# A change to a kernel

A Trainium2 kernel in raw Bass. Each change is traced through the code before it is run; then its result is given, and at the end why.

## The inputs

From the reference program:

~~~python
kernel_name = 'mk_macaron_d1_jaxref_r8_1a96ea'
~~~

The reference program's inputs, by name, type and shape:

~~~text
L0_attn_x: float32 [2, 1024, 128]
L0_attn_W_dkv: float32 [128, 32]
L0_attn_W_uk: float32 [32, 512]
L0_attn_W_uv: float32 [32, 512]
L0_attn_W_dq: float32 [128, 64]
L0_attn_W_uq: float32 [64, 512]
L0_attn_W_qr: float32 [64, 256]
L0_attn_W_kr: float32 [128, 32]
L0_attn_W_out: float32 [512, 128]
L0_attn_idx_wq: float32 [128, 256]
L0_attn_idx_wk: float32 [128, 64]
L0_attn_idx_w: float32 [4]
L0_attn_raw_delta: float32 [16]
L0_ffn_w_qkv: float32 [128, 384]
L0_ffn_w_o: float32 [128, 128]
L0_ffn_g1: float32 [128]
L0_ffn_b1: float32 [128]
L0_ffn_wg: float32 [128, 8]
L0_ffn_w1: float32 [8, 128, 512]
L0_ffn_bb1: float32 [8, 512]
L0_ffn_w2: float32 [8, 512, 128]
L0_ffn_bb2: float32 [8, 128]
L0_ffn_g2: float32 [128]
L0_ffn_b2: float32 [128]
~~~

## The kernel

This version passes the check below. Parts that the changes do not touch are left out, as marked.

~~~python
from contextlib import ExitStack
import numpy as np
import concourse.bass as bass
from concourse import mybir
F32 = mybir.dt.float32
BF16 = mybir.dt.bfloat16
F32R = mybir.dt.float32r
U32 = mybir.dt.uint32
F16 = mybir.dt.float16
ALU = mybir.AluOpType
ACT = mybir.ActivationFunctionType
AX_X = mybir.AxisListType.X
P = 128
B, L, D = 2, 1024, 128
TOK = B * L
NT = TOK // P
TB = L // P
BANK = 512
NG = TOK // BANK
H, HD = 16, 8
PAIRS = B * H // 2
E, F = 8, 512
FC = F // P
FFN_EPS = 1e-5
NEG = -1.0e30
PARTS = 2
STRIP = 32
VW = HD + 1
TILE = 64
PRODS = PARTS * PARTS * HD
MAXROWS = 3
ROWS = PRODS + MAXROWS
RING = 4
NH, DH, DC, DCQ, DR = 8, 64, 32, 64, 32
NIH = 4
LW, KTS = 64, 96
NSEL = KTS - LW
HALF = DR // 2
BT = 16
NB = B * L // BT
GB = BT // 4
PHASES = B * TB // 2
PER = NB // PHASES
GR = 6
OHR = 8
SHIFT = 4
AHEAD = 5
OHPARTS = 3
ROWKV = 2 * DR + DC
ROWG = ROWKV + DC
SCALE2 = float((DH + DR) ** -0.5)
def far_tile(q):
    return q // 4 * TB + 4 + q % 4
def near_tile(q):
    return q // 4 * TB + 3 - q % 4
def place(i):
    q, r = divmod(i, PER)
    far = (r // 2) % 2 == 0
    return q, far, (far_tile if far else near_tile)(q), 2 * (r // 4) + r % 2
def position(d):
    q, k = divmod(d, 8)
    return q * PER + 4 * (k // 2) + k % 2
def chunks(tile, k):
    tt = tile % TB
    return tt + (1 if k >= 4 or tt == 0 else 0)
def onehots():
    units = []
    for i in range(NB):
        q, far, tile, k = place(i)
        if not far:
            units += [(i, c) for c in range(chunks(tile, k))]
    return units
def tile_of(s):
    return (near_tile if s % 2 else far_tile)(s // 2)
def scores_of(s):
    return tile_of(s) % TB * P + LW
def index_units():
    units = []
    for q in range(PHASES):
        base = PER * (q - 1) - SHIFT
        for half in range(2):
            units += [(base - 5 + 2 * half + h // 2, 2 * q, half, h) for h in range(NIH)]
        units += [(base + 4 + h // 2, 2 * q + 1, 0, h) for h in range(NIH)]
        units += [(base + 7, 2 * q, None, None)]
    return sorted(units, key=lambda u: u[0])
def select_steps():
    steps = []
    for q in range(PHASES):
        base = PER * (q - 1) - SHIFT
        steps += [(base - 3, 2 * q, "add0"), (base - 1, 2 * q, "add1")]
        steps += [(base + x // 2, 2 * q, x) for x in range(11)] + [(base + 6, 2 * q, "out")]
        steps += [(base + 6, 2 * q + 1, "add0")]
        steps += [(base + 7 + x // 2, 2 * q + 1, x) for x in range(11)] + [(base + 13, 2 * q + 1, "out")]
    return sorted(steps, key=lambda u: u[0])
ONEHOTS = onehots()
OH_AT = {i: [n for n, u in enumerate(ONEHOTS) if u[0] == i] for i in range(NB)}
INDEX = index_units()
IX_AT = {u[1:]: v for v, u in enumerate(INDEX)}
SCORED = [v for v, u in enumerate(INDEX) if u[2] is not None]
STEPS = select_steps()
QORDER = [1, 3, 4, 6, 0, 2, 5, 7]
QPLACE = [QORDER.index(t) for t in range(TB)]
MSLOTS = 5
# ... lines 104 to 107 left out
UNITS = len(PASS1)
GROUPS = [(0, 1), (2, 3), (4, 5), (6, 7), (8,)]
GROUP_OF = [g for u in range(UNITS) for g, us in enumerate(GROUPS) if u in us]
EARLY = 4
HALFWAY = 5
S_RING = 3
PT_RING = 6
TOTAL = UNITS * PAIRS
def first_block(g, kc):
    return [t >= kc for t in QORDER[4 * g:4 * g + 4]].index(True)
def places(u):
    at, out = 0, []
    for g, kc in PASS2[u]:
        p = first_block(g, kc)
        out.append((g, kc, p, at))
        at += 4 - p
    assert at == 4
    return out
def diagonals(u):
    return [at for g, kc, p, at in places(u) if QORDER[4 * g + p] == kc]
CUT = [u for u in range(UNITS) if diagonals(u)]
VSIZE = (2 * TB - 1) * VW + STRIP
ROW_LOADS = 16 * (2 * 3 + 1)
ARENA = 36992 * 4
def constants():
    f = np.float32
    q, k = np.arange(P)[:, None], np.arange(P)[None, :]
    sel = LW + np.arange(NSEL)[None, :]
    override = sel > q
    sign = np.where(np.arange(P) % DR < HALF, -1.0, 1.0)[:, None]
    c = {"ident": np.eye(P),
         "mask_qk": np.where(k > q, NEG, 0.0),
         "iota8": np.broadcast_to(np.arange(E), (P, E)),
         "nonlocal": np.where(k <= q, 3e38, -3e38),
         "keep": np.where(override, 0.0, 1.0),
         "fill": np.where(override, np.broadcast_to(sel, (P, NSEL)), 0.0),
         "key": np.arange(P)[:, None] + P * np.arange(4)[None, :],
         "swap": np.eye(P)[np.arange(P) ^ HALF],
         "sign": sign}
    return {n: np.ascontiguousarray(v.astype(f)) for n, v in c.items()}
def block_masks():
    g, h, t = (a.reshape(-1, 1) for a in np.meshgrid(np.arange(BT // 4), np.arange(NH), np.arange(4), indexing="ij"))
    k, tok = np.arange(P)[None, :], 4 * g + t
    own = np.where(k // NSEL == t, 0.0, -NEG)
    valid = [(k >= 16 * r + tok + 1) & (k <= 16 * r + tok + LW) for r in range(4)] + [np.broadcast_to(k >= LW, (P, P))]
    return np.ascontiguousarray(np.concatenate([np.concatenate([np.where(v, 0.0, -NEG), own], 1) for v in valid], 1).astype(np.float32))
def rotations():
    theta = (1.0 / np.float32(10000.0) ** (np.float32(2.0) * np.arange(HALF, dtype=np.float32) / np.float32(DR))).astype(np.float32)
    th = np.tile(theta.astype(np.float64), P // HALF)[:, None]
    t = np.arange(L)
    sign = np.where(np.arange(P) % DR < HALF, -1.0, 1.0)[:, None]
    tabs = []
    for pos in (t, np.where(t < LW, t, 2 * t - (LW - 1))):
        a = pos[None, :] * th
        tabs += [np.cos(a), sign * np.sin(a)]
    return np.ascontiguousarray(np.stack(tabs, 1).astype(np.float32))
def const_layout():
    at, off = {}, 0
    for n, v in constants().items():
        at[n] = (off, v.shape[1])
        off += v.shape[1]
    return at, off
def build(nc, ins, const_ap, rot_ap, mask_ap, out):
    at, width = const_layout()
    ffn = {n[7:]: a for n, a in ins.items() if n.startswith("L0_ffn_")}
    attn = {n[8:]: a for n, a in ins.items() if n.startswith("L0_attn_")}
    q_rows = nc.dram_tensor("q_rows", (PAIRS, 2, PARTS, HD, L), F32, kind="Internal").ap()
    k_rows = nc.dram_tensor("k_rows", (PAIRS, 2, HD, PARTS, L), F32, kind="Internal").ap()
    zero_rows = nc.dram_tensor("zero_rows", (MAXROWS, L), F32, kind="Internal").ap()
    wt_rows = nc.dram_tensor("wt_rows", (E, TOK), F32, kind="Internal").ap()
    kv_rows = nc.dram_tensor("kv_rows", (B * L, ROWG), F32, kind="Internal").ap()
    idx_rows = nc.dram_tensor("idx_rows", (PHASES, P * NSEL), F16, kind="Internal").ap()
    with ExitStack() as ctx:
        def sb(name, shape, dt=F32):
            return ctx.enter_context(nc.sbuf_tensor(name, shape, dt))
        def sem(name):
            return ctx.enter_context(nc.semaphore(name))
        twin = [ctx.enter_context(nc.psum_tensor(f"twin{i}", [P, 2 * BANK], F32)) for i in range(4)]
        bank = [twin[i // 2][:, i % 2 * BANK:(i % 2 + 1) * BANK] for i in range(8)]
        const = sb("const", [P, width])
        def cst(name):
            o, n = at[name]
            return const[:, o:o + n]
        ident = cst("ident")
        ident_b = sb("ident_b", [P, P], BF16)
        mask_qk = sb("mask_qk_b", [P, 4, P], BF16)
        X = sb("X", [P, NT, D])
        XN = sb("XN", [P, NT, D])
        XT = sb("XT", [P, TOK])
        ATT = sb("ATT", [P, NT, D])
        ACC = ATT[:, :, :].rearrange("p t d -> p (t d)")
        HN = sb("HN", [P, NT, D])
        stats = sb("stats", [P, NT, 6])
        mv = sb("mv", [P, NT, 2])
        vareps = sb("vareps", [P, NT])
        rstd = sb("rstd", [P, NT])
        neghalf = sb("neghalf", [P, NT])
        w_qkv = sb("w_qkv", [P, 3 * D])
        w_o = sb("w_o", [P, D])
        wg = sb("wg", [P, E])
        gains = sb("gains", [P, 4, D])
# ... lines 209 to 212 left out
        WKV = sb("WKV", [P, 2 * DR + DC])
        WIQ = sb("WIQ", [P, NIH * DH])
        WIK = sb("WIK", [P, 2 * DH])
        WDQ = sb("WDQ", [P, DCQ])
        WQR = sb("WQR", [DCQ, NH * DR])
        AQ = sb("AQ", [DCQ, NH * DC])
        MO = sb("MO", [P, NH * DC // P, D])
        idx_w = sb("idx_w", [P, NIH])
        delta_col = sb("delta_col", [P, 6])
        RT = sb("RT", [P, NSEL])
# ... lines 223 to 232 left out
        IDX = sb("IDX", [P, PHASES, P // 4], U32)
        arena_at = -(-nc.sbuf_base // 32) * 32
        arena = sb("arena", [P, ARENA // 4])
        views = {}
        def view(part, shape, dt=F32, rows=P):
            n = int(np.prod(shape)) * (2 if dt == BF16 else 4) // 4
            off = views.get(part, 0)
# ... lines 240 to 255 left out
        XR = [view("experts", (TOK,), F32R) for part in range(2)]
        W1R = [[view("experts", (F,), F32R) for part in range(2)] for i in range(2)]
        W2R = [[view("experts", (FC, D), F32R) for part in range(2)] for i in range(2)]
        WT = view("experts", (TOK,), rows=E)
        WB = [view("experts", (TOK,)) for i in range(2)]
        YW = [view("experts", (BANK,)) for i in range(2)]
        VA = view("ffn", (PAIRS, 2, TB, VW))
        QB = [view("ffn", (L,), F32R) for i in range(RING)]
        KB = [view("ffn", (L,), F32R) for i in range(RING)]
        VS = [view("ffn", (VSIZE,)) for i in range(RING)]
        OT = view("ffn", (BANK,))
        PT = [view("ffn", (2, BANK)) for i in range(PT_RING)]
# ... lines 268 to 270 left out
        MB = view("ffn", (P,), BF16)
        MT = view("ffn", (P,))
# ... lines 273 to 276 left out
        QALL = view("sel", (NH, TOK))
        OA = QALL[0:DC]
        RAW = QALL.rearrange("p h t -> p (h t)")
        ROT = QALL[:, NH // 2:, L:]
        CQ = QALL[0:DCQ, NH // 2:NH // 2 + 2, 0:L]
        KL = view("sel", (B, LW + L))
        KVS = view("sel", (NT, ROWG))
        KV64 = view("sel", (NT, DC))
        views["sel2"] = views["tab"] = views["sel"]
        QT = [view("sel", (L,)) for i in range(2)]
        TAB = [view("tab", (8, P), BF16) for part in range(OHPARTS)]
        views["oax"] = views["sel"]
        QI = view("sel", (2, TOK))
        OAX = view("oax", (NH * DC // P, TOK))
        KI = view("sel", (TOK,))
        RLS = view("sel", (4, BANK))
        RL = [RLS[:, i, :] for i in range(4)]
        MASKF = RLS.rearrange("p a n -> p (a n)")[:, 0:5 * 2 * P]
        SC = [view("sel", (L,)) for i in range(2)]
        T1 = SC[0]
        WOUT = SC[1][:, 0:4 * D].rearrange("p (j d) -> p j d", d=D)
        UQT = SC[1][:, 4 * D:6 * D].rearrange("p (j d) -> p j d", d=DCQ)
        UKT = SC[1][:, 6 * D:7 * D].rearrange("p (j d) -> p j d", d=DC)
        UVT = SC[1][:, 7 * D:8 * D].rearrange("p (j d) -> p j d", d=DC)
        G = [view("sel", (GB, ROWG)) for i in range(GR)]
# ... lines 302 to 304 left out
        MU, QRD, QRL = ([t[:, i * L:(i + 1) * L] for i in range(2)] for t in (ATTf, HNf, XNf))
        OH = [XNf.bitcast(BF16)[:, i * BANK:(i + 1) * BANK] for i in range(OHR)]
        REST = XNf[:, 0:8 * P].rearrange("p (t n) -> p t n", n=P)
        GTS = [HNf[:, i * BANK:(i + 1) * BANK] for i in range(3)]
        PTS = [ATTf[:, i * 3 * P:(i + 1) * 3 * P] for i in range(2)]
        PB = [ATTf[:, 6 * P + i * 2 * P:6 * P + (i + 1) * 2 * P] for i in range(3)]
        QS = [ATTf[:, 3 * BANK + i * 2 * P:3 * BANK + (i + 1) * 2 * P] for i in range(2)]
        IDXB = XT[:, :].bitcast(F16)
# ... lines 313 to 322 left out
        setup_done, filled, masks_ready = sem("setup_done"), sem("filled"), sem("masks_ready")
# ... lines 324 to 331 left out
        s1_done, max_done, top_ready, mb_ready, mt_done, mt_ready, maxrow_loaded = (sem(n) for n in ("s1_done", "max_done", "top_ready", "mb_ready", "mt_done", "mt_ready", "maxrow_loaded"))
# ... lines 333 to 381 left out
        def sp_maxrows(sp, c, it, buf):
            sp.wait_ge(mt_ready, PAIRS * c + it + 1)
            for s in range(2):
                r, j = TILE * s + PRODS, s * MAXROWS * TB
                sp.dma_start(QB[buf][r:r + MAXROWS, :].bitcast(F32).rearrange("r (t q) -> r t q", q=P),
                             MT[j:j + MAXROWS * TB, :]).then_inc(maxrow_loaded, 16)
        def sp_spill(sp, c, b):
            sp.wait_ge(low_done, 8 * c + 8 // B * (b + 1))
            pairs, t = slice(b * (PAIRS // B), (b + 1) * (PAIRS // B)), slice(b * L, (b + 1) * L)
            for r in range(PARTS):
                sp.dma_start(q_rows[pairs, :, r].rearrange("j s d t -> (j s) d t"), qparts[:, r, t].bitcast(F32)).then_inc(rows_spilled[b], 16)
            sp.dma_start(k_rows[pairs].rearrange("j s d r t -> (j s d) r t"), kparts[:, :, t].bitcast(F32)).then_inc(rows_spilled[b], 16)
        def sp_expert(sp, c, e, buf):
            if not isinstance(e, int):
                sp.wait_ge(split_done, E * c + e - 1)
            w1e = w1_d[e] if isinstance(e, int) else w1_d[bass.ds(e, 1)].rearrange("a d f -> (a d) f")
            w2e = w2_d[e] if isinstance(e, int) else w2_d[bass.ds(e, 1)].rearrange("a p c d -> p (a c) d")
            sp.dma_start(W1[buf], w1e).then_inc(ew_loaded[buf], 16)
            sp.dma_start(W2[buf], w2e).then_inc(ew_loaded[buf], 16)
        def sp_weights(sp, c, e, buf):
            if not isinstance(e, int):
                sp.wait_ge(acc_done, ACC0 + NG * E * c + NG * (e - 1))
            row = wt_rows[e:e + 1] if isinstance(e, int) else wt_rows[bass.ds(e, 1)]
            sp.dma_start(WB[buf], row.rearrange("a t -> (a t)").partition_broadcast(P)).then_inc(wb_loaded[buf], 16)
        def sp_ffn(sp, c):
# ... lines 407 to 410 left out
            if c == 0:
                sp.wait_ge(zeroed, 1)
                sp.dma_start(zero_rows, PT[0][0:MAXROWS, :, :].rearrange("p s n -> p (s n)")).then_inc(zero_stored, 16)
            sp_spill(sp, c, 0)
            sp.wait_ge(zero_stored, 16)
# ... lines 416 to 438 left out
        def sp_sel_loads(sp):
            sp.wait_ge(w_loaded, 16 * 10)
            for dst, src in ((WKV[:, 0:DR], attn["W_kr"]), (WKV[:, DR:DR + HALF], attn["W_kr"][:, HALF:]),
                             (WKV[:, DR + HALF:2 * DR], attn["W_kr"][:, 0:HALF]), (WKV[:, 2 * DR:], attn["W_dkv"]),
                             (WIQ[:, :], attn["idx_wq"]), (WIK[:, 0:DH], attn["idx_wk"]), (WIK[:, DH:], attn["idx_wk"]),
                             (WDQ[:, :], attn["W_dq"]), (WQR[:, :], attn["W_qr"]),
                             (idx_w[:, :], attn["idx_w"].partition_broadcast(P))):
                sp.dma_start(dst, src).then_inc(sel_w_loaded, 16)
            for x in range(P // HALF):
                sp.dma_start(delta_col[x * HALF:(x + 1) * HALF, 0:1], attn["raw_delta"].rearrange("(i a) -> i a", a=1)).then_inc(delta_loaded, 16)
            sp.dma_start(bb1[:, :, :], ffn["bb1"].rearrange("e (f p) -> p e f", p=P), allow_slow_non_contiguous=True).then_inc(bb1_loaded, 16)
        def sp_near(sp, q):
            sp.wait_ge(near_ready, q + 1)
            sp.dma_start(idx_rows[q:q + 1].rearrange("a (p k) -> p (a k)", k=NSEL), bidh[:, q % 2, :]).then_inc(idx_stored, 16)
            sp.wait_ge(idx_stored, 16 * (q + 1))
            if q == 0:
                sp.wait_ge(cq_ready, 4)
            for half in range(2):
                if q:
                    sp.wait_ge(oh_ready, len([i for i, c in ONEHOTS if i < q * PER - PER // 2 * (1 - half)]))
                k = slice(half * 4 * BANK, (half + 1) * 4 * BANK)
                sp.dma_start(IDXB[:, k], idx_rows[q][k].partition_broadcast(P)).then_inc(idxb_loaded[half], 16)
        def sp_moved(sp, q):
            sp.wait_ge(oa_ready, 4 * (q + 1))
            for tile in (far_tile(q), near_tile(q)):
                t = slice(tile * P, (tile + 1) * P)
                for h in range(NH):
                    sp.dma_start(OAX[h % 4 * DC:(h % 4 + 1) * DC, h // 4, t], OA[:, h, t]).then_inc(oa_moved[q // 4], 16)
# ... lines 467 to 506 left out
        def pool_rstd(pool, n):
            for k in range(2):
                h = slice(k * NT // 2, (k + 1) * NT // 2)
                pool.wait_ge(var_ready, 2 * n + k + 1)
                pool.tensor_tensor(rstd[:, h], vareps[:, h], neghalf[:, h], ALU.pow).then_inc(rstd_ready, 1)
# ... lines 512 to 524 left out
        def pool_fill(pool, c):
            pool.memset(VA[:, :, :, :, HD:VW], 1.0)
            if c == 0:
                pool.memset(PT[0][0:MAXROWS, :, :], 0.0).then_inc(zeroed, 1)
            pool.wait_ge(xn_ready, NG * (2 * c + 1))
            pool.memset(MB.bitcast(F32), 0.0)
# ... lines 531 to 539 left out
        def pool_maxrows(pool, c, it):
# ... lines 541 to 546 left out
            if not isinstance(turned_before, int) or turned_before:
                pool.wait_ge(mt_done, turned_before)
            pool.tensor_scalar(parts[0], rowmax[:, :, :], -1.0, None, ALU.mult)
            pool.tensor_scalar(maxrest[:, :, :], rowmax[:, :, :], -1.0, None, ALU.mult)
# ... lines 551 to 569 left out
        def pool_step(pool, c, b, it, buf, left, visit):
            for u in range(HALFWAY, UNITS):
                pool_cut(pool, c, it, buf, u)
            if left >= 1:
                for u in range(HALFWAY):
                    pool_cut(pool, c, it + 1, (buf + 1) % RING, u)
            if left >= 2:
                pool_maxrows(pool, c, it + 2)
# ... lines 578 to 605 left out
        def pe_turn(pe, tile, n, ready, base):
            for g in range(NG):
                pe.wait_ge(ready, base + g + 1)
                for t in range(4):
                    m = pe.transpose(bank[g][:, t * P:(t + 1) * P], tile(4 * g + t), ident)
                m.then_inc(turned, 1)
        def pe_pass1(pe, c, it, buf, u, visit, slot):
            n = PAIRS * c + it
            if u == 0:
                pe.wait_ge(rows_loaded[buf], ROW_LOADS * (PAIRS // RING * c + visit + 1))
            at = 0
            for j, (qt, k0, blocks) in enumerate(PASS1[u]):
                for s in range(2):
                    r = slice(TILE * s, TILE * (s + 1))
                    q = QPLACE[qt]
                    m = pe.matmul(bank[2 * slot + s][:, at * P:(at + blocks) * P], QB[buf][r, q * P:(q + 1) * P],
                                  KB[buf][r, k0 * P:(k0 + blocks) * P], start=(j == 0), stop=True, skip_group_check=True)
                at += blocks
            if PASS1[u][0][0] == PASS1[u][0][1]:
                for s in range(2):
                    m = pe.matmul(bank[2 * slot + s][:, :], ident_b[:, :], mask_qk[:, :, :].rearrange("p a q -> p (a q)"),
                                  start=False, stop=True, skip_group_check=True)
            m.then_inc(s1_done, 1)
        def pe_maxrows(pe, c, it):
            n = PAIRS * c + it
            pe.wait_ge(att_done, ATT0 + n - 1)
            pe.wait_ge(mb_ready, n + 1)
            pe.transpose(bank[7][:, :].bitcast(BF16)[:, 0:P], MB, ident_b[:, :]).then_inc(mt_done, 1)
        def pe_scores(pe, c, it, buf, u, left):
            n = PAIRS * c + it
            m = UNITS * it + u
            if u == 0:
                pe.wait_ge(maxrow_loaded, 32 * n + 32)
            if left >= 2:
                pe.wait_ge(max_done, MAX0 + TOTAL * c + m + UNITS + EARLY - 1)
            else:
                pe.wait_ge(max_done, MAX0 + TOTAL * c + min(m + UNITS + EARLY - 1, TOTAL))
                pe.wait_ge(exp_done, EXP0 + TOTAL * c + m - S_RING + 1)
            slot = 2 * u % S_RING
            for j, (g, kc, p, at) in enumerate(places(u)):
                for s in range(2):
                    r = slice(TILE * s, TILE * (s + 1))
                    x = pe.matmul(bank[2 * slot + s][:, at * P:(at + 4 - p) * P], KB[buf][r, kc * P:(kc + 1) * P],
                                  QB[buf][r, (4 * g + p) * P:(4 * g + 4) * P], start=(j == 0), stop=True, skip_group_check=True)
            x.then_inc(st_done, 1)
        def pe_next(pe, c, it, buf, m, u, visit):
            pe.wait_ge(exp_done, EXP0 + TOTAL * c + m)
            pe_pass1(pe, c, it, buf, u, visit, (2 * ((u + HALFWAY) % UNITS) + 1) % S_RING)
        def pe_values(pe, c, it, buf, group):
# ... lines 655 to 658 left out
                pe.wait_ge(exp_done, EXP0 + UNITS * n + GROUPS[group][-1] + 1)
            pe.wait_ge(cut_done, len(CUT) * n + len([u for u in CUT if u <= GROUPS[group][-1]]))
            for u in GROUPS[group]:
                for g, kc, p, at in places(u):
                    for s in range(2):
                        r = (2 * s + g) * STRIP
                        v = (s * TB + kc) * VW
                        m = pe.matmul(bank[6][r:r + STRIP, p * P:], VS[buf][:, v:v + STRIP],
                                      PT[(UNITS * buf + u) % PT_RING][:, s, at * P:(at + 4 - p) * P], start=(kc == 0), stop=True,
                                      skip_group_check=True)
            m.then_inc(pv_done, 1)
        def pe_outputs(pe, c, it):
            pe.wait_ge(att_done, ATT0 + PAIRS * c + it)
            pe.wait_ge(ot_ready, OT0 + PAIRS * c + it + 1)
            for t in range(4):
                m = pe.transpose(bank[7][:, t * P:(t + 1) * P], OT[:, t * P:(t + 1) * P], ident)
            m.then_inc(o_turned, 1)
        def pe_step(pe, c, b, it, buf, left, visit):
            two, one = (buf + 2) % RING, (buf + 1) % RING
            for u in range(HALFWAY, UNITS):
                pe_scores(pe, c, it, buf, u, left)
                if left >= 2:
                    pe_next(pe, c, it + 2, two, UNITS * it + u, u - HALFWAY, visit + (buf + 2) // RING)
                if u == HALFWAY:
                    pe_values(pe, c, it, buf, 1)
                if u == HALFWAY + 1 and left >= 1:
                    pe_maxrows(pe, c, it + 1)
                if u == HALFWAY + 2:
                    pe_values(pe, c, it, buf, 2)
                if u == HALFWAY + 3:
                    pe_values(pe, c, it, buf, 3)
            if left == 0:
                pe_values(pe, c, it, buf, 4)
                pe_outputs(pe, c, it)
                return
            for u in range(HALFWAY):
                pe_scores(pe, c, it + 1, one, u, left)
                if left >= 2:
                    pe_next(pe, c, it + 2, two, UNITS * (it + 1) + u, u + EARLY, visit + (buf + 2) // RING)
                if u == 0:
                    pe_values(pe, c, it, buf, 4)
                if u == 2:
                    pe_outputs(pe, c, it)
                if u == 4:
                    pe_values(pe, c, it + 1, one, 0)
        def pe_ffn(pe, c):
# ... lines 705 to 720 left out
            for g in range(NG):
# ... lines 722 to 724 left out
                m.then_inc(v_done, 1)
            pe.wait_ge(masks_ready, 1)
            pe.wait_ge(va_ready, NG * (c + 1))
            pe.wait_ge(low_done, 8 * (c + 1))
# ... lines 729 to 759 left out
            for gq in range(NG):
                pe.wait_ge(wt_ready, NG * c + gq + 1)
                pe.matmul(bank[4 + gq][:, :], bb2[:, :], WT[:, gq * BANK:(gq + 1) * BANK], start=True, stop=True).then_inc(b2_done, 1)
            pe.wait_ge(acc0_ready, NG * (c + 1))
            pe.wait_ge(xr2_ready, NG * (c + 1))
# ... lines 765 to 770 left out
        def run_experts(eng, expert, c):
            with eng.Fori(0, E // 2 - 1) as i:
                for k in range(2):
                    expert(eng, c, i * 2 + k, k, i, False)
            for k in range(2):
                expert(eng, c, E - 2 + k, k, E // 2 - 1, k == 1)
        def run_steps(eng, step, c):
            per = PAIRS // B // RING
            for b in range(B):
                n = per - (b == B - 1)
                with eng.Fori(0, n) as i:
                    for k in range(RING):
                        step(eng, c, b, i * RING + b * (PAIRS // B) + k, k, PAIRS, i + b * per)
            for k in range(RING):
                step(eng, c, B - 1, PAIRS - RING + k, k, RING - 1 - k, B * per - 1)
# ... lines 786 to 807 left out
        def pe_sel(pe):
# ... lines 809 to 829 left out
            for n in range(8):
                pe.matmul(bank[n][:, :], WIQ[:, (n % 2) * P:(n % 2 + 1) * P], XT[:, (n // 2) * BANK:(n // 2 + 1) * BANK],
                          start=True, stop=True).then_inc(qi_done, 1)
            for n in range(4):
                pe.wait_ge(qi_ready, n + 1)
                pe.matmul(bank[n][:, :], WIK[:, :], XT[:, n * BANK:(n + 1) * BANK], start=True, stop=True).then_inc(ki_done, 1)
            for q in range(4):
                pe.wait_ge(qi_ready, 5 + q)
# ... lines 838 to 845 left out
            for n in range(4):
                if n >= 2:
                    pe.wait_ge(kv_ready, n - 1)
                pe.matmul(bank[2 + n][0:ROWKV, :], WKV[:, :], XT[:, n * BANK:(n + 1) * BANK], start=True, stop=True).then_inc(kt_done, 1)
            for n in range(4):
                if n < 2:
                    pe.wait_ge(kv_ready, 3 + n)
                else:
                    pe.wait_ge(cq_ready, n - 1)
                pe.matmul(bank[6 + n % 2][0:DCQ, :], WDQ[:, :], XT[:, n * BANK:(n + 1) * BANK], start=True, stop=True).then_inc(cq_done, 1)
            pe_index(pe, INDEX[IX_AT[0, None, None]])
            pe.wait_ge(cq_ready, 4)
# ... lines 858 to 901 left out
        def pe_raw_queries(pe, n):
            g, b = n // B, n % B
            for half in range(2):
                blk = slice(half * BANK, (half + 1) * BANK)
                if n >= 1:
                    pe.wait_ge(qt_ready, 2 * (n - 1) + half + 1)
                pe.matmul(bank[2 + half][:, :], AQ[:, g * P:(g + 1) * P], CQ[:, b, blk], start=True, stop=True).then_inc(qt_done, 1)
                if n >= 1:
                    pe.wait_ge(mu_ready, 2 * (n - 1) + half + 1)
                pe.matmul(bank[6 + half][:, :], WQR[:, g * P:(g + 1) * P], CQ[:, b, blk], start=True, stop=True).then_inc(mu_done, 1)
        def pe_index(pe, unit):
            _, s, half, h = unit
# ... lines 914 to 917 left out
            if half is None:
                pe.wait_ge(far_ready, s // 2 + 1)
                pe.transpose(o[0:NSEL, 0:P], bidf[:, s // 2 % 2, :], ident).then_inc(ix_done, 1)
                return
            tile = tile_of(s)
# ... lines 923 to 925 left out
            pe.matmul(o[:, 0:hi - lo], QI[r, h // 2, tile * P:(tile + 1) * P], KI[r, b * L + lo:b * L + hi],
                      start=True, stop=True).then_inc(ix_done, 1)
        def pe_keys(pe, x):
            q, far, tile, k = place(x)
# ... lines 930 to 945 left out
        def pe_scored(pe, x):
# ... lines 947 to 958 left out
            v = 4 if tile % TB == 0 and k < 4 else k % 4
            pe.matmul(o[:, 0:2 * P], ident_b[:, :], maskb[:, v, :], start=False, stop=True, skip_group_check=True).then_inc(s_done, 1)
        def pe_turned(pe, x):
            q, far, tile, k = place(x)
            pe.wait_ge(pn_ready, x + 1)
            if x >= 1:
                pe.wait_ge(pts_ready, x)
            for part in range(2):
                m = pe.transpose(bank[6][:, part * P:(part + 1) * P], PB[x % 3][:, part * P:(part + 1) * P], ident)
            if not far:
                for g in range(GB):
                    m = pe.transpose(bank[6][:, 2 * P + g * DC:2 * P + (g + 1) * DC],
                                     GTS[x % 3][2 * DR:ROWKV, g * P:(g + 1) * P], ident[2 * DR:ROWKV, 2 * DR:ROWKV])
            m.then_inc(tp_done, 1)
# ... lines 973 to 986 left out
        def act_turn(act, n, gain=None, bias=None):
            for g in range(NG):
                act.wait_ge(turned, NG * n + g + 1)
                dst = XT[:, g * BANK:(g + 1) * BANK]
                if gain is None:
                    m = act.activation(dst, bank[g][:, :], ACT.Copy)
                else:
                    m = act.activation(dst, bank[g][:, :], ACT.Identity, scale=gain, bias=bias)
                m.then_inc(xt_ready, 1)
        def act_exp(act, c, it, buf, u):
            n = PAIRS * c + it
            act.wait_ge(st_done, UNITS * n + u + 1)
            old = u - PT_RING
            act.wait_ge(pv_done, PV0 + len(GROUPS) * (n if old >= 0 else n - 1) + GROUP_OF[old % UNITS] + 1)
            act.activation(PT[(UNITS * buf + u) % PT_RING].rearrange("p s n -> p (s n)"), twin[2 * u % S_RING][:, :], ACT.Exp,
                           scale=float(HD) ** -0.5).then_inc(exp_done, 1)
        def act_maxrow(act, c, it):
            n = PAIRS * c + it
            act.wait_ge(mt_done, n + 1)
            if not isinstance(n, int) or n:
                act.wait_ge(maxrow_loaded, 32 * n)
            act.activation(MT[0:2 * MAXROWS * TB, :], bank[7][:, :].bitcast(BF16)[0:2 * MAXROWS * TB, 0:P], ACT.Copy).then_inc(mt_ready, 1)
        def act_step(act, c, b, it, buf, left, visit):
            n = PAIRS * c + it
            one = (buf + 1) % RING
            for u in range(HALFWAY, UNITS):
                act_exp(act, c, it, buf, u)
                if left >= 1 and u == HALFWAY + 1:
                    act_maxrow(act, c, it + 1)
            if left >= 1:
                for u in range(2):
                    act_exp(act, c, it + 1, one, u)
            act.wait_ge(pv_done, PV0 + len(GROUPS) * (n + 1))
            act.wait_ge(o_turned, OTURN0 + n)
            act.activation(OT[:, :], bank[6][:, :], ACT.Copy).then_inc(ot_ready, 1)
            if left >= 1:
                for u in range(2, HALFWAY):
                    act_exp(act, c, it + 1, one, u)
        def act_ffn(act, c):
            n_turn = (0, 4)[c]
            act_turn(act, n_turn)
            for n in range(8):
                act.wait_ge(qk_done, 8 * c + n + 1)
                b, k = n // 4, n % 4
                t = b * L + k % 2 * BANK
                act.activation((qparts, kparts)[k // 2][:, 0, t:t + BANK], bank[4 + k][:, :], ACT.Copy).then_inc(high_done, 1)
            for g in range(NG):
                act.wait_ge(v_done, NG * c + g + 1)
# ... lines 1035 to 1052 left out
            for gq in range(NG):
                act.wait_ge(w8_turned, NG * c + gq + 1)
                act.activation(WT[:, gq * BANK:(gq + 1) * BANK], bank[gq][0:E, :], ACT.Copy).then_inc(wt_ready, 1)
            for gq in range(NG):
                act.wait_ge(b2_done, NG * c + gq + 1)
                act.activation(ACC[:, gq * BANK:(gq + 1) * BANK], bank[4 + gq][:, :], ACT.Copy).then_inc(acc0_ready, 1)
            run_experts(act, act_expert, c)
        def act_expert(act, c, e, buf, visit, last):
            act.activation(bias1[buf][:, :], bb1[:, :, :].rearrange("p e f -> p (e f)")[:, bass.ds(e * FC, FC)], ACT.Copy)
            act.drain()
            for tb in range(NG):
                u = E * NG * c + e * NG + tb
                act.wait_ge(y_done, Y0 + u - 1)
                for f in range(FC):
                    act.wait_ge(a_done, u * FC + f + 1)
                    act.activation(H1[tb % 2][:, f, :], bank[f][:, :], ACT.Gelu_apprx_tanh, bias=bias1[buf][:, f:f + 1])
                    act.activation(H1R[tb % 2][0][:, f, :], bank[f][:, :], ACT.Gelu_apprx_tanh,
                                   bias=bias1[buf][:, f:f + 1]).then_inc(gelu_done, 1)
        def act_log(act, tensors):
            act.drain()
            for t in tensors:
                act.activation(t, t, ACT.Exp, scale=-1.0)
            act.drain()
            for t in tensors:
                m = act.activation(t, t, ACT.Ln, bias=1.0)
            return m
        def act_sel(act):
            act.wait_ge(delta_loaded, 16 * 8)
            act.activation(delta_col[:, 1:2], delta_col[:, 0:1], ACT.Exp, scale=-1.0).then_inc(sig_ready, 1)
            act.wait_ge(uqk_turned, 1)
            act.activation(UQT.rearrange("p a b -> p (a b)"), bank[4][:, 0:NH // 2 * DCQ], ACT.Copy).then_inc(uqk_ready, 1)
            act.activation(UKT.rearrange("p a b -> p (a b)"), bank[5][:, 0:NH // 2 * DC], ACT.Copy).then_inc(uqk_ready, 1)
            act.activation(UVT.rearrange("p a b -> p (a b)"), bank[5][:, NH // 2 * DC:NH * DC], ACT.Copy).then_inc(uqk_ready, 1)
            act.wait_ge(prep_done, 1)
            for k in range(2):
                act.activation(AQ[:, :].rearrange("p (j s c) -> p s j c", s=2, c=DC)[:, k],
                               bank[6 + k][0:DCQ, 0:NH // 2 * DC].rearrange("p (j c) -> p j c", c=DC), ACT.Copy).then_inc(prep_ready, 1)
            act.activation(MO[:, :, :].rearrange("p a d -> p (a d)"), bank[4][:, 0:NH * DC // P * D], ACT.Copy).then_inc(prep_ready, 1)
            act.wait_ge(ang_ready, 1)
            act.activation(delta_col[:, 3:5], delta_col[:, 1:3], ACT.Sin).then_inc(trig_ready, 1)
            act_turn(act, 3)
            for n in range(8):
                act.wait_ge(qi_done, n + 1)
                act.activation(QI[:, n % 2, (n // 2) * BANK:(n // 2 + 1) * BANK], bank[n][:, :], ACT.Copy).then_inc(qi_ready, 1)
            for q in range(4):
                act.wait_ge(kv_done, q + 1)
# ... lines 1099 to 1106 left out
            for n in range(4):
                act.wait_ge(kt_done, n + 1)
                act.activation(ATTf[0:2 * DR, n * BANK:(n + 1) * BANK], bank[2 + n][0:2 * DR, :], ACT.Abs)
                b, t = n // 2, (n % 2) * BANK
                act.activation(KL[2 * DR:ROWKV, b, LW + t:LW + t + BANK], bank[2 + n][2 * DR:ROWKV, :], ACT.Copy).then_inc(kt_c, 1)
            act_log(act, (ATTf[0:2 * DR, :],)).then_inc(kt_log, 1)
            for n in range(4):
                act.wait_ge(cq_done, n + 1)
                act.activation(CQ[:, n // 2, (n % 2) * BANK:(n % 2 + 1) * BANK], bank[6 + n % 2][0:DCQ, :], ACT.Copy).then_inc(cq_ready, 1)
            act_index(act, INDEX[IX_AT[0, None, None]])
            for n in range(2 * B):
# ... lines 1118 to 1149 left out
        def act_index(act, unit):
# ... lines 1151 to 1154 left out
            if half is None:
                q = s // 2
                src = o[0:NSEL, 0:P].rearrange("p (g t) -> p t g", t=4)
                for t in range(4):
                    m = act.activation(IDX[t * NSEL:(t + 1) * NSEL, q, :], src[:, t, :], ACT.Copy)
                    m.then_inc(ix_out if t == 3 else idx_ready, 1)
                return
            n = min(scores_of(s), (half + 1) * BANK) - half * BANK
# ... lines 1163 to 1170 left out
        def act_queries(act, j):
            _, _, tile, k = place(2 * j)
            t0 = tile * P + k * BT
            if j >= 2:
                act.wait_ge(s_done, 2 * j - 2)
            act.activation(QS[j % 2].rearrange("p (g h t) -> p g h t", h=NH, t=4),
                           QALL[:, :, t0:t0 + 2 * BT].rearrange("p h (g t) -> p g h t", t=4), ACT.Copy).then_inc(qs_ready, 1)
        def act_turned(act, x):
            far = place(x)[1]
            act.wait_ge(tp_done, x + 1)
            if x >= 2:
                act.wait_ge(ob_done, x - 1)
            n = 2 * P if far else 3 * P
            act.activation(PTS[x % 2][:, 0:n], bank[6][:, 0:n], ACT.Copy).then_inc(pts_ready, 1)
        def act_weights(act, x):
            act.wait_ge(min_ready, x + 1)
            if x >= 3:
                act.wait_ge(tp_done, x - 2)
            act.activation(PB[x % 3], bank[2 + x % 2][:, 0:2 * P], ACT.Exp, scale=-1.0, bias=col[:, x % 3:x % 3 + 1],
                           accum_out=total[:, x % 3:x % 3 + 1]).then_inc(pb_ready, 1)
        def act_scaled(act, x):
            act.wait_ge(inverse_ready, x + 1)
            act.activation(PB[x % 3], PB[x % 3], ACT.Identity, scale=inverse[:, x % 3:x % 3 + 1]).then_inc(pn_ready, 1)
        def dve_norm(dve, src, dst, n, done):
            for k, h in enumerate(dve_sums(dve, src)):
                dve.wait_ge(rstd_ready, 2 * n + k + 1)
                for t in h:
                    m = dve.tensor_scalar(dst[:, t, :], src[:, t, :], mv[:, t, 0:1], rstd[:, t:t + 1], ALU.subtract, ALU.mult)
                    if done is not None and t % 4 == 3:
                        m.then_inc(done, 1)
        def dve_sums(dve, src):
            halves = [range(h * NT // 2, (h + 1) * NT // 2) for h in range(2)]
            for h in halves:
                for t in h:
                    dve.bn_stats(stats[:, t, :], src[:, t, :])
                dve.drain()
                for t in h:
                    dve.bn_aggr(mv[:, t, :], stats[:, t, :])
                dve.drain()
                dve.tensor_scalar(vareps[:, h[0]:h[-1] + 1], mv[:, h[0]:h[-1] + 1, 1], FFN_EPS, None, ALU.add).then_inc(var_ready, 1)
            return halves
        def dve_max(dve, c, it, u):
# ... lines 1213 to 1230 left out
        def dve_maxrows(dve, c, it):
            n = PAIRS * c + it
            dve.drain()
            if not isinstance(n, int) or n:
                dve.wait_ge(mb_ready, n)
            dve.tensor_reduce(rowmax[:, :, :].rearrange("p s t -> p (s t)"), partial[:, :, :, :].rearrange("p s t j -> p (s t) j"),
                              AX_X, ALU.max).then_inc(top_ready, 1)
            dve.drain()
        def dve_outputs(dve, c, b, it):
            dve.wait_ge(o_turned, OTURN0 + PAIRS * c + it + 1)
            o = bank[7][:, :].rearrange("p (t s h d) -> p s h t d", t=4, s=2, h=2)
            for s in range(2):
                dve.reciprocal(rsum[:, s, :, :], o[:, s, :, :, HD])
            dve.drain()
            att = ATT[:, :, :].rearrange("p t d -> p (t d)")[:, b * L:(b + 1) * L].rearrange("p (h t d) -> p h t d", h=2, d=D)
            for s in range(2):
                m = dve.tensor_tensor(att[:, :, :, bass.ds((it - b * TB) * (2 * HD) + s * HD, HD)], o[:, s, :, :, 0:HD],
                                      rsum[:, s, :, :].unsqueeze(3).broadcast_to([P, 2, 4, HD]), ALU.mult)
            m.then_inc(att_done, 1)
        def dve_step(dve, c, b, it, buf, left, visit):
            if left >= 2:
                for u in range(UNITS):
                    dve_max(dve, c, it + 2, u)
                dve_maxrows(dve, c, it + 2)
            dve_outputs(dve, c, b, it)
        def dve_split(dve, c, e, buf, visit):
            dve.wait_ge(ew_loaded[buf], 32 * (E // 2 * c + 1 + visit))
            for w, parts in ((W1[buf], W1R[buf]), (W2[buf], W2R[buf])):
                dve.tensor_scalar(parts[0][...], w, 1.0, None, ALU.mult)
            dve.drain()
            for w, parts in ((W1[buf], W1R[buf]), (W2[buf], W2R[buf])):
                m = dve.tensor_tensor(parts[1][...], w, parts[0][...].bitcast(F32), ALU.subtract)
            m.then_inc(split_done, 1)
        def dve_expert(dve, c, e, buf, visit, last):
            for tb in range(NG + 1):
# ... lines 1266 to 1271 left out
                if tb >= 1:
                    t, k = slice((tb - 1) * BANK, tb * BANK), (tb - 1) % 2
                    if tb == 1:
                        dve.wait_ge(wb_loaded[buf], 16 * (E // 2 * c + 1 + visit))
                    dve.wait_ge(y_done, Y0 + u)
                    dve.tensor_tensor(YW[k], bank[4 + k][:, :], WB[buf][:, t], ALU.mult).then_inc(acc_done, 1)
                    dve.drain()
                    m = dve.tensor_tensor(ACC[:, t], ACC[:, t], YW[k], ALU.add)
                    if last and tb == NG:
                        m.then_inc(sum_ready, 1)
                    if tb == 2 and not last:
                        dve_split(dve, c, e + 1, 1 - buf, visit + buf)
        def dve_ffn(dve, c):
            ln = (0, 4)[c]
            dve_norm(dve, X, XN, ln, xn_ready)
            if c == 0:
                dve.wait_ge(const_loaded, 16)
                dve.tensor_copy(ident_b[:, :], ident)
                dve.tensor_copy(mask_qk[:, :, :], cst("mask_qk").unsqueeze(1).broadcast_to([P, 4, P])).then_inc(masks_ready, 1)
            for n in range(8):
                b, k = n // 4, n % 4
                t = slice(b * L + k % 2 * BANK, b * L + (k % 2 + 1) * BANK)
                p = (qparts, kparts)[k // 2]
                dve.wait_ge(high_done, 8 * c + n + 1)
                dve.tensor_tensor(p[:, 1, t], bank[4 + k][:, :], p[:, 0, t].bitcast(F32), ALU.subtract).then_inc(low_done, 1)
            dve.memset(partial[:, :, :, :], -3.0e38)
            dve.drain()
            dve.wait_ge(filled, RING * c + 1)
            for it in range(2):
                for u in range(UNITS):
                    dve_max(dve, c, it, u)
                dve_maxrows(dve, c, it)
            run_steps(dve, dve_step, c)
            dve_split(dve, c, 0, 0, 0)
# ... lines 1306 to 1324 left out
            def per_tile(k):
                return g16[:, k, :].unsqueeze(2).broadcast_to([P, NT, E])
# ... lines 1327 to 1379 left out
        def dve_sel(dve):
# ... lines 1381 to 1442 left out
            for n in range(2 * B):
                halves = [slice(half * BANK, (half + 1) * BANK) for half in range(2)]
                dve.wait_ge(mu_log, n + 1)
                for half in range(2):
                    m = MU[n % 2][:, halves[half]]
                    dve.scalar_tensor_tensor(m, bank[6 + half][:, :], 0.0, m, ALU.max, ALU.add).then_inc(mu_ready, 1)
                dve.drain()
                if n >= 2:
                    dve.wait_ge(q_placed[n % 2], 16 * 16 * (n // 2))
                for k, dst in ((0, QRD[n % 2]), (1, QRL[n % 2])):
# ... lines 1453 to 1457 left out
                    dve.drain()
                    dve.tensor_tensor(dst, dst, T1, ALU.add).then_inc(qr_ready, 1)
                    dve.drain()
            for u in STEPS:
# ... lines 1462 to 1507 left out
        def dve_select(dve, unit):
# ... lines 1509 to 1511 left out
            if step in ("add0", "add1"):
# ... lines 1513 to 1515 left out
                for h in range(1, NIH):
# ... lines 1517 to 1520 left out
                    dve.scalar_tensor_tensor(o, RL[(r - 1) % 4][:, 0:n] if h == 1 else o,
                                             sgp[:, h - 1:h] if h < NIH - 1 else sg[:, h - 1:h], RL[r % 4][:, 0:n],
                                             ALU.mult, ALU.add).then_inc(sc_used, 2 if h == 1 else 1)
                return
            if step == "out":
                f = bidf[:, q % 2, :]
                if s % 2 == 0:
# ... lines 1528 to 1530 left out
                    dve.drain()
                    dve.tensor_scalar(f, f, float(tile // TB * L), None, ALU.add).then_inc(far_ready, 1)
                    return
                fh = bidh[:, q % 2, :]
                if q >= 2:
                    dve.wait_ge(idx_stored, 16 * (q - 1))
                if tile % TB == 0:
# ... lines 1538 to 1540 left out
                    dve.drain()
                    dve.tensor_tensor(fh, near0[:, :], cst("fill"), ALU.add).then_inc(near_ready, 1)
                else:
                    dve.tensor_copy(fh, bidx[:, :]).then_inc(near_ready, 1)
# ... lines 1545 to 1556 left out
        def dve_onehot(dve, x):
            q, far, tile, k = place(x)
            if far:
                return
            dve.wait_ge(idxb_loaded[k // 4], 16 * (q + 1))
            for c, n in enumerate(OH_AT[x]):
                if n >= OHR:
                    dve.wait_ge(gt_done, ONEHOTS[n - OHR][0] + 1)
                dve.tensor_scalar(OH[n % OHR], IDXB[:, k * BANK:(k + 1) * BANK], cst("key")[:, c:c + 1], None, ALU.is_equal)\
                   .then_inc(oh_ready, 1)
        def dve_keys(dve, x):
            dve.wait_ge(gt_done, x + 1)
            if x >= 3:
                dve.wait_ge(tp_done, x - 2)
            dve.tensor_tensor(GTS[x % 3][0:ROWKV].rearrange("p (t j) -> p t j", j=NSEL),
                              bank[4 + x % 2][0:ROWKV, :].rearrange("p (t j) -> p t j", j=NSEL),
                              RT[0:ROWKV, :].unsqueeze(1).broadcast_to([ROWKV, BT, NSEL]), ALU.mult).then_inc(gts_ready, 1)
        def dve_least(dve, x):
            dve.wait_ge(s_done, x + 1)
            if x >= 3:
                dve.wait_ge(pb_ready, x - 2)
            dve.tensor_reduce(col[:, x % 3:x % 3 + 1], bank[2 + x % 2][:, 0:2 * P], AX_X, ALU.min).then_inc(min_ready, 1)
        def dve_inverse(dve, x):
            dve.wait_ge(pb_ready, x + 1)
            dve.reciprocal(inverse[:, x % 3:x % 3 + 1], total[:, x % 3:x % 3 + 1]).then_inc(inverse_ready, 1)
        def dve_attended(dve, j):
            dve.wait_ge(ob_done, 4 * j + 4)
            o = bank[7][j % 4 * DC:(j % 4 + 1) * DC, :]
            for pair in range(2):
                _, _, tile, k = place(4 * j + 2 * pair)
                t0 = tile * P + k * BT
                cols = slice(pair * 2 * P, (pair + 1) * 2 * P)
                m = dve.tensor_copy(OA[:, :, t0:t0 + 2 * BT].rearrange("p h (g t) -> p g h t", t=4),
                                    o[:, cols].rearrange("p (g h t) -> p g h t", h=NH, t=4))
            m.then_inc(oa_ready, 1)
        @block.sync
        def _(sp):
            sp.dma_start(X[:, :, :], attn["x"].rearrange("b (t p) d -> p (b t) d", p=P)).then_inc(x_loaded, 16)
            sp_expert(sp, 0, 0, 0)
            sp_expert(sp, 0, 1, 1)
            sp_sel_loads(sp)
            sp_ffn(sp, 0)
            sp_sel(sp)
            sp_ffn(sp, 1)
            sp.wait_ge(x_ready, 3)
            sp.dma_start(out.rearrange("b (t p) d -> p (b t) d", p=P), X[:, :, :]).then_inc(stored, 16)
            sp.wait_ge(stored, 16)
        @block.gpsimd
        def _(pool):
            pool.memset(neghalf[:, :], -0.5)
            pool.memset(spare[:, 0:1], 0.0).then_inc(setup_done, 1)
            pool.drain()
            pool_ffn(pool, 0)
            pool_sel(pool)
            pool_ffn(pool, 1)
        @block.tensor
        def _(pe):
            pe.wait_ge(const_loaded, 16)
            pe.wait_ge(w_loaded, 16 * 10)
            pe_ffn(pe, 0)
            pe_sel(pe)
            pe_ffn(pe, 1)
        @block.scalar
        def _(act):
# ... lines 1621 to 1627 left out
            act.wait_ge(setup_done, 1)
            act.activation(spare[:, 1:2], spare[:, 0:1], ACT.Copy).then_inc(exp_done, EXP0)
            act.activation(spare[:, 2:3], spare[:, 0:1], ACT.Copy).then_inc(gelu_done, GELU0)
            act_ffn(act, 0)
            act_sel(act)
            act_ffn(act, 1)
        @block.vector
        def _(dve):
            dve.memset(spare[:, 4:5], 0.0).then_inc(pv_done, PV0)
            dve.memset(spare[:, 5:6], 0.0).then_inc(o_turned, OTURN0)
            dve.memset(spare[:, 18:19], 0.0).then_inc(ot_ready, OT0)
            dve.memset(spare[:, 6:7], 0.0).then_inc(att_done, ATT0)
            dve.memset(spare[:, 7:8], 0.0).then_inc(y_done, Y0)
            dve.memset(spare[:, 8:9], 0.0).then_inc(acc_done, ACC0)
            dve.memset(spare[:, 9:10], 0.0).then_inc(max_done, MAX0)
            dve.wait_ge(x_loaded, 16)
            dve_ffn(dve, 0)
            dve_sel(dve)
            dve_ffn(dve, 1)
_INS = ["L0_attn_x", "L0_attn_W_dkv", "L0_attn_W_uk", "L0_attn_W_uv", "L0_attn_W_dq", "L0_attn_W_uq", "L0_attn_W_qr",
# ... lines 1648 to 1650 left out
def kernel(**inputs):
# ... lines 1652 to 1655 left out
    for name in _INS:
        a = np.ascontiguousarray(inputs[name])
        arrays[f"in_{name}"] = a
        aps[name] = nc.dram_tensor(f"in_{name}", a.shape, mybir.dt.from_np(a.dtype), kind="ExternalInput").ap()
    table = np.ascontiguousarray(np.concatenate(list(constants().values()), axis=1))
    arrays["in_constants"] = table
    const_ap = nc.dram_tensor("in_constants", table.shape, F32, kind="ExternalInput").ap()
    out = nc.dram_tensor("out_x", (B, L, D), F32, kind="ExternalOutput").ap()
    turns = rotations()
    arrays["in_rotations"] = turns
    rot_ap = nc.dram_tensor("in_rotations", turns.shape, F32, kind="ExternalInput").ap()
    masks = block_masks()
    arrays["in_masks"] = masks
    mask_ap = nc.dram_tensor("in_masks", masks.shape, F32, kind="ExternalInput").ap()
# ... lines 1670 to 1673 left out
~~~

## The check

Each version is built for the chip and then run in the instruction-level simulator with its race detector on. The run must end, and the outputs must be finite and agree with the reference within bounds. A version can fail by a data race, a semaphore race, a deadlock, NaN or inf, wrong values, a read of memory that it has not written, or a refusal by the build. The simulator fills memory that was never written with NaN and refuses most reads of bytes that still belong to an earlier tile. The race detector takes semaphore waits and drains, with what follows from them, as order. Queue order serves between TensorE's matmuls and transposes, except in the row-tile case below; on another engine it does not order a compute instruction's write after an earlier compute instruction's read, whatever the distance. It also counts as data races, when nothing orders them, two engines on one PSUM bank and 32-partition quadrant, reads included; two matmuls from different row tiles of one tiling mode into one bank and quadrant; and two Pool instructions in which different Q7 cores both read or both write the same 16 partitions, the cores being counted from each operand's start partition. A wait on an engine's compute instruction covers its earlier compute instructions. Most reads of SBUF or PSUM bytes last written under another tensor's name are refused, padding included.

## Change 1, to the kernel above

~~~diff
--- before.py
+++ after.py
@@ -136,7 +136,7 @@
     override = sel > q
     sign = np.where(np.arange(P) % DR < HALF, -1.0, 1.0)[:, None]
     c = {"ident": np.eye(P),
-         "mask_qk": np.where(k > q, NEG, 0.0),
+         "mask_qk": np.where(k[:, 0:TILE] > q % TILE, NEG, 0.0),
          "iota8": np.broadcast_to(np.arange(E), (P, E)),
          "nonlocal": np.where(k <= q, 3e38, -3e38),
          "keep": np.where(override, 0.0, 1.0),
@@ -190,7 +190,8 @@
             return const[:, o:o + n]
         ident = cst("ident")
         ident_b = sb("ident_b", [P, P], BF16)
-        mask_qk = sb("mask_qk_b", [P, 4, P], BF16)
+        mask_steps = sb("mask_steps", [P, 3 * TILE], BF16)
+        half_ident = sb("half_ident", [P, 3 * TILE], BF16)
         X = sb("X", [P, NT, D])
         XN = sb("XN", [P, NT, D])
         XT = sb("XT", [P, TOK])
@@ -622,9 +623,11 @@
                                   KB[buf][r, k0 * P:(k0 + blocks) * P], start=(j == 0), stop=True, skip_group_check=True)
                 at += blocks
             if PASS1[u][0][0] == PASS1[u][0][1]:
-                for s in range(2):
-                    m = pe.matmul(bank[2 * slot + s][:, :], ident_b[:, :], mask_qk[:, :, :].rearrange("p a q -> p (a q)"),
-                                  start=False, stop=True, skip_group_check=True)
+                for h in range(2):
+                    for s in range(2):
+                        r, w = slice(TILE * s, TILE * (s + 1)), slice(TILE * (1 - h), TILE * (3 - h))
+                        m = pe.matmul(bank[2 * slot + s][:, :].rearrange("p (a k) -> p a k", k=P), half_ident[r, w],
+                                      mask_steps[r, w].unsqueeze(1).broadcast_to([TILE, 4, P]), start=False, stop=True, skip_group_check=True)
             m.then_inc(s1_done, 1)
         def pe_maxrows(pe, c, it):
             n = PAIRS * c + it
@@ -1287,7 +1290,12 @@
             if c == 0:
                 dve.wait_ge(const_loaded, 16)
                 dve.tensor_copy(ident_b[:, :], ident)
-                dve.tensor_copy(mask_qk[:, :, :], cst("mask_qk").unsqueeze(1).broadcast_to([P, 4, P])).then_inc(masks_ready, 1)
+                dve.memset(half_ident[:, :], 0.0)
+                dve.memset(mask_steps[:, 0:TILE], 0.0)
+                dve.memset(mask_steps[:, 2 * TILE:], NEG)
+                dve.drain()
+                dve.tensor_tensor(half_ident[:, TILE:2 * TILE], ident[:, 0:TILE], ident[:, TILE:], ALU.add)
+                dve.tensor_copy(mask_steps[:, TILE:2 * TILE], cst("mask_qk")).then_inc(masks_ready, 1)
             for n in range(8):
                 b, k = n // 4, n % 4
                 t = slice(b * L + k % 2 * BANK, b * L + (k % 2 + 1) * BANK)
~~~

### Trace

**Step 1. The hunks.**
- Hunk 1: the constant `mask_qk` shrinks from [128,128] to [128,64], with value NEG where k > q % 64. `width` drops by 64 and later offsets in `const` move.
- Hunk 2: `mask_qk_b` [P,4,P] bf16 is replaced by `mask_steps` and `half_ident`, each [P,192] bf16.
- Hunk 3: in `pe_pass1` two full-height mask matmuls become four 64-row matmuls over (h, s) into `bank[2*slot+s]`. The moving operand has a step-0 dim, the output is viewed as [P,4,P], and `s1_done` rides on the last one.
- Hunk 4: in `dve_ffn`, three memsets, a drain, a `tensor_tensor` and a `tensor_copy` that carries `masks_ready`.

**Step 2. Constant offsets and space.** `k[:, 0:TILE]` is (1,64) and `q % TILE` is (128,1), so the result is (128,64). `const_layout` and the table in `kernel` both come from `constants()`, and `cst` reads offsets from `at`, so the offsets agree. The DMA that loads `const` is in lines left out. SBUF per partition goes from 1024 bytes to 384 + 384 = 768, and `const` loses 256 bytes. The total shrinks. `arena_at` is rounded from `nc.sbuf_base`, so it follows the shift.

**Step 3. Who writes the new tensors?**
- `half_ident`: the memset covers columns 0:192, then the add rewrites 64:128. `dve.drain()` lies between them, so the write-after-write is ordered.
- `mask_steps`: the memsets cover 0:64 (0) and 128:192 (NEG), and the copy covers 64:128. The three ranges are disjoint and fill all 192 columns, so no byte is read unwritten.
- NEG = -1e30 is finite in bf16, which has the fp32 exponent range.
- The add reads `ident[:, 0:64]` and `ident[:, 64:]`, both in `const`, after `dve.wait_ge(const_loaded, 16)`. Both inputs start at partition 0, so the two-quadrant hang condition for VectorE inputs does not arise.
- Neighbours on VectorE: `tensor_copy(ident_b, ident)` before, and the `low_done` subtracts after, touch none of these bytes.

**Step 4. Is TensorE's read ordered after those writes?** `masks_ready` is incremented by the final copy. The check states that a wait on an engine's compute instruction covers its earlier compute instructions, so the add into `half_ident` and the `ident_b` copy are covered. `pe.wait_ge(masks_ready, 1)` stands in `pe_ffn` before the attention part. There is still one increment under `c == 0`, so the count is unchanged. The calls between that wait and the first `pe_pass1` are left out. The `qk_done` and `v_done` matmuls precede the wait and pass 1 needs their results, which places it after.

**Step 5. Values.** The add gives half_ident[p, 64+j] = I[p,j] + I[p,64+j] = 1 where j = p % 64. For either s, local row i = p − 64s holds its 1 at column 64+i. Likewise mask_steps[p, 64+j] = NEG where j > i.
- h = 0: w = 64:192. The stationary operand is [64,128] with lhsT[i,m] = 1 at m = i, and zero for m ≥ 64. The moving operand has column k<64 equal to the triangle (k > i) and columns 64..127 equal to NEG. Output row m<64 gets NEG for k > m, as the old mask did. Rows 64..127 get 0.
- h = 1: w = 0:128. lhsT[i,m] = 1 at m = 64+i. Moving columns 0..63 are 0, and column 64+j is NEG where j > i. Output row 64+i gets NEG where k > 64+i. Rows 0..63 get 0.
- Spot check: q = 10, k = 11 gives NEG and k = 10 gives 0. q = 70, k = 63 gives 0, k = 70 gives 0 (j = 6, i = 6) and k = 71 gives NEG. q = 127 is unmasked everywhere.
- The terms 0 × NEG are zero, since NEG is finite.

The sum of the two matmuls equals `np.where(k > q, NEG, 0)` on each of the four 128-column blocks, which is the old addend exactly.

**Step 6. Accumulation bits.** Both new matmuls per bank use `start=False`. The Trainium skill, in "PSUM — Partial Sum Buffer", states that such a matmul adds where the written bit is set and overwrites where it is clear. The preceding score matmuls open with `start=(j == 0)` and set the bits on the columns they write, over 128 partitions. `PASS1` is left out, so its column cover is not visible. If a column were uncovered, h = 0 would overwrite it with its half and h = 1 would add the other half, which again gives the full mask. Either case matches the old result.

**Step 7. Row tiles on one bank?** This is the main suspicion, since the check counts two row tiles of one tiling mode on one bank and quadrant as a race. Take slot = 1, banks 2 and 3. The issue order is:
- score matmuls: s=0 rows 0:64 into bank 2, s=1 rows 64:128 into bank 3;
- (h0,s0) rows 0:64 into bank 2; (h0,s1) rows 64:128 into bank 3;
- (h1,s0) rows 0:64 into bank 2; (h1,s1) rows 64:128 into bank 3.

`r` depends on s alone and so does the bank, `bank[2 * slot + s]`. Slots 0 and 2 give banks 0/1 and 4/5 with the same parity. `pe_scores` uses the same `r = slice(TILE * s, TILE * (s + 1))` with `bank[2 * slot + s]`. Even banks see only row tile 0 and odd banks only row tile 64, so no bank receives two row tiles. Both operands start at partition 64s, matching the tile position rule.

**Step 8. Does `s1_done` on (h1,s1) cover bank 2·slot, written by the other row tile?** The Trainium skill, in "TensorE: Matmul & The Clock Gate", states that matmuls start and end in program order even when packed in tiles, so one increment on the last is sound. The check also says a wait covers earlier instructions of that engine. The reader `dve_max` is left out. The increment count stays at one per unit, and no wait was removed.

A related question is the loss of the full-height matmul between 64-row ones. In `pe_step` the next writer of the same banks is `pe_scores`, with the same row tile per bank and its `max_done` waits intact. Banks 6 and 7 are not touched by the hunk.

**Step 9. Operand legality.** The moving operand is [64,4,128] bf16 with steps (row, 0, 1), 512 elements, at the limit of 128×512. The output is [128,4,128] fp32, contiguous, exactly one bank. The stationary operand is [64,128] bf16, starting at byte 128 or 0 of its row, element aligned. Partitions come from dim 0 only. On a step of 0 in a TensorE moving operand the Trainium skill does not say. The dims are step and count pairs, which can encode it, and the output was reshaped to match the three dims. This stays the one open point, and a refusal at build is possible but not shown by any printed line. The odd-size memsets do not arise: 192 and 64 bf16 elements are whole words.

**Step 10. Weighing.** No fault is certain. Values match the old mask, all bytes are written and ordered by the drain and `masks_ready`, and semaphore counts are unchanged. The riskiest new access is the 64-row mask matmul into a shared score bank. It is closed by `r, w = slice(TILE * s, TILE * (s + 1)), ...` together with `bank[2 * slot + s]`, which binds each bank to one row tile. The residual risk is a build refusal of the broadcast moving operand. The forecast is a pass.

Verdict before the run: it passes the check (chance of passing: 85 in 100).

### Result

The version passed the check. It also gave the right result on a Trainium2 chip.

## Why change 1 passed

A near version failed with a data race:

~~~text
PsumBankConflict: PSUM bank conflict (core 0): PE WRITE(twin1) and the earlier PE WRITE(twin1) both use PSUM bank 3, partitions 0-31, and nothing orders them: the earlier instruction is PE instruction #74 and engine PE is only synchronized with PE instructions through #56. PSUM collision: two Tensor Engine matmuls from different row tiles (stationary operands at SBUF partitions 64 and 0, tiling mode 64x128) write the same PSUM bank quadrant (partitions 0-127 and 0-127) without ordering. The PE array runs different row tiles of one tiling mode concurrently; on trn2 this is NRT error 1004 (PSUM_COLLISION) at 4 or more fp32 columns per matmul and silently wrong sums at 1-2 columns.
[cut]
~~~

From that version to this one (the hunks that bear on the fault; 5 others are left out):

~~~diff
--- before.py
+++ after.py
@@ -624,8 +625,8 @@
             if PASS1[u][0][0] == PASS1[u][0][1]:
                 for h in range(2):
-                    for r in range(2):
-                        rows = slice(TILE * r, TILE * (r + 1))
-                        m = pe.matmul(bank[2 * slot + (r + h) % 2][:, :], ident_b[rows, :], mask_qk[rows, :, :].rearrange("p a q -> p (a q)"),
-                                      start=False, stop=True, skip_group_check=True)
+                    for s in range(2):
+                        r, w = slice(TILE * s, TILE * (s + 1)), slice(TILE * (1 - h), TILE * (3 - h))
+                        m = pe.matmul(bank[2 * slot + s][:, :].rearrange("p (a k) -> p a k", k=P), half_ident[r, w],
+                                      mask_steps[r, w].unsqueeze(1).broadcast_to([TILE, 4, P]), start=False, stop=True, skip_group_check=True)
             m.then_inc(s1_done, 1)
         def pe_maxrows(pe, c, it):
@@ -1299,5 +1291,10 @@
                 dve.wait_ge(const_loaded, 16)
                 dve.tensor_copy(ident_b[:, :], ident)
-                dve.tensor_copy(mask_qk[:, :, :], cst("mask_qk").unsqueeze(1).broadcast_to([P, 4, P])).then_inc(masks_ready, 1)
+                dve.memset(half_ident[:, :], 0.0)
+                dve.memset(mask_steps[:, 0:TILE], 0.0)
+                dve.memset(mask_steps[:, 2 * TILE:], NEG)
+                dve.drain()
+                dve.tensor_tensor(half_ident[:, TILE:2 * TILE], ident[:, 0:TILE], ident[:, TILE:], ALU.add)
+                dve.tensor_copy(mask_steps[:, TILE:2 * TILE], cst("mask_qk")).then_inc(masks_ready, 1)
             for n in range(8):
                 b, k = n // 4, n % 4
~~~

The easiest place to break is the mask matmul in `pe_pass1`, now 64 rows high. The deciding rule is in the check, the message and the Trainium skill, "PSUM — Partial Sum Buffer", which agree: matmuls from different row tiles of one tiling mode run concurrently, so queue order does not separate their writes to one bank and quadrant.

This version takes both `r = slice(TILE * s, TILE * (s + 1))` and `bank[2 * slot + s]` from `s`. The score matmuls before it do the same, so each score bank keeps one row tile in this phase. The half of the output rows is chosen by the column window `w` of `half_ident` and `mask_steps`, not by the partition range.

The near version wrote `bank[2 * slot + (r + h) % 2]` from `ident_b[rows, :]`. With slot 1, bank 3 gets rows 64:128 from the s = 1 scores and from h = 0, r = 1. It then gets rows 0:64 from h = 1, r = 0, with no wait between. That fits the message: bank 3, `twin1`, partitions 64 and 0, mode 64x128. Instruction #74 is likely one of those row-64 matmuls. At 512 columns the message names error 1004; no chip run of the near version is shown.

The trace in hindsight. The forecast was right, for the real cause. Step 7 decided it by tying row tile and bank to `s`.

One sentence of step 7 is false as worded: "odd banks only row tile 64". That holds for `pe_pass1` and `pe_scores`. `pe_raw_queries` writes `bank[2 + half]`, so bank 3, from `AQ`, 64 rows at partition 0, in another phase. The other half, "Even banks see only row tile 0", is too wide as well: `pe_turned` writes bank 6 from `GTS[x % 3][2 * DR:ROWKV, ...]`, which starts at partition 64.

The byte counts (1024, 768, 256) and the mask values of step 5 recount correctly. Step 4's reason for placing `pe_pass1` after `masks_ready` does not follow: that pass 1 needs results produced before the wait does not put it after the wait, and the calls are left out. Steps 6 and 8 lacked `PASS1` and `dve_max`. Step 9's doubt about the step-0 moving operand is settled for this operand: it built and gave the right result on the chip.

To carry over. When a full-height matmul is split into 64-row matmuls, list for each PSUM bank the start partition of every matmul that writes it between waits. For matmuls of one tiling mode that write the same quadrants, the bank index must follow the same variable as the row slice, or a wait or an explicit drain must separate the row tiles.
